# A change to a kernel

A Trainium2 kernel in raw Bass. Each change is traced through the code before it is run; then its result is given, and at the end why.

## The inputs

The reference program's inputs, by name, type and shape:

~~~text
x: float32 [2, 512, 128]
ctx_768: float32 [2, 32, 96]
L0_attn_W_attn: float32 [128, 384]
L0_attn_b_attn: float32 [384]
L0_attn_W_proj: float32 [128, 128]
L0_attn_b_proj: float32 [128]
L0_xattn_Wq: float32 [128, 1024]
L0_xattn_Wk: float32 [96, 1024]
L0_xattn_Wv: float32 [96, 1024]
L0_xattn_Wo: float32 [1024, 128]
L0_xattn_bo: float32 [128]
L0_ffn_router_w: float32 [8, 128]
L0_ffn_gate_w: float32 [8, 352, 128]
L0_ffn_up_w: float32 [8, 352, 128]
L0_ffn_down_w: float32 [8, 128, 352]
~~~

## The kernel

This version passes the check below. Parts that the changes do not touch are left out, as marked.

~~~python
from contextlib import ExitStack
import concourse.bass as bass
from concourse import mybir
F32 = mybir.dt.float32
BF16 = mybir.dt.bfloat16
I32 = mybir.dt.int32
ALU = mybir.AluOpType
ACT = mybir.ActivationFunctionType
AX = mybir.AxisListType
P = 128
B, T, D = 2, 512, 128
QT = T // P
NT = B * QT
H, DH = 16, 8
GH = 4
# ... lines 16 to 22 stand in the diff
XC = XH * XD // P
XS = XH * CT
# ... lines 25 to 35 stand in the diff
    for qt in reversed(range(QT)):
        heads = {3: 1, 2: 1, 1: 2, 0: 2}[qt]
        units += [(qt, j, heads) for j in range(0, GH, heads)]
    return units
def decoder_layer(nc, x, ctx_t, w_attn, b_attn_qk, b_attn_v, w_proj, b_proj, wq_t, wk, wv, wo, bo,
                  router_t, gate_up, down, consts, out):
    units = max_units()
    assert len(units) == UNITS
    with ExitStack() as ctx:
        def sb(name, shape, dt=F32):
# ... lines 46 to 54 stand in the diff
        tile_edges = cst[:, o0:o0 + E * NT].rearrange("p (e k) -> p e k", e=E)
# ... lines 56 to 65 stand in the diff
        b_v_sb = sb("b_v_sb", [P, D])
        w_proj_sb = sb("w_proj_sb", [P, D])
        b_proj_sb = sb("b_proj_sb", [P, D])
# ... lines 69 to 71 left out
        x_sb = sb("x_sb", [P, NT, D])
        xb = sb("xb", [P, NT, D])
        xn = sb("xn", [P, NT, D])
        xn_t = sb("xn_t", [P, B, T])
        stat = sb("stat", [P, 3, NT, 6])
        mv = sb("mv", [P, 3, NT, 2])
        var_eps = sb("var_eps", [P, 3, NT])
        rstd = sb("rstd", [P, 3, NT])
        part = sb("part", [P, 2, 3, B, T], BF16)
        qs = sb("qs", [P, B * H, T], BF16)
        ks = sb("ks", [P, B * H, T], BF16)
        gate_up_sb = qs[:].rearrange("p h t -> p (h t)").bitcast(F32)[:, 0:E * 2 * I]
# ... lines 84 to 93 stand in the diff
        rest = room[:, 2 * B * T:4 * B * T].rearrange("p (w b t) -> p w b t", w=2, b=B)
        o0, n = 4 * B * T, XH * XD
        wk_sb = room[0:CW, o0:o0 + n]
# ... lines 97 to 105 stand in the diff
        k_blk = sb("k_blk", [P, XC, B, 2, CT])
        v_blk = sb("v_blk", [P, XC, B, 2, CT])
        a_sb = sb("a_sb", [P, B, XS])
        bm_sb = sb("bm_sb", [P, B, 4, D])
        tr_sb = sb("tr_sb", [P, 4, P])
        x1 = sb("x1", [P, NT, D])
        x1b = sb("x1b", [P, NT, D])
        xn2 = sb("xn2", [P, 2, D])
        xm = sb("xm", [P, 2, XH])
        xe = sb("xe", [P, 2, XS])
# ... lines 116 to 123 stand in the diff
        chosen = sb("chosen", [P, NT, E])
        chosen_bf = sb("chosen_bf", [P, NT, E], BF16)
        over = sb("over", [P, E, NT])
        expert_tiles = sb("expert_tiles", [P, E])
        zeros_e = sb("zeros_e", [P, E])
        tiles_end = sb("tiles_end", [P, E])
        run_start = sb("run_start", [P, E])
        slot_e = sb("slot_e", [P, NT, E])
        slot_f = sb("slot_f", [P, NT])
        slot = sb("slot", [P, NT], I32)
# ... lines 134 to 150 stand in the diff
            attn_tr attn_t_ready x1_mm x1_ready x1b_ready ln2_stats rstd2 xn2_ready xn2_tr xn2_t_ready
# ... lines 152 to 159 stand in the diff
            return ps[:, n, :]
        S_BANK = (0, 1)
        ST_BANK = (2, 4)
        O_BANK = 6
        MISC = 7
        @block.sync
        def _(sp):
            sp.dma_start(x_sb[:, 0:QT, :], x[0].rearrange("(t p) d -> p t d", p=P)).then_inc(s["x0_in"], 16)
            sp.dma_start(cst[:], consts).then_inc(s["const_in"], 16)
            sp.dma_start(w_attn_sb[:], w_attn).then_inc(s["w_attn_in"], 16)
            sp.dma_start(x_sb[:, QT:NT, :], x[1].rearrange("(t p) d -> p t d", p=P)).then_inc(s["x1_in"], 16)
            sp.dma_start(ctx_sb[:], ctx_t).then_inc(s["ctx_in"], 16)
            sp.dma_start(wk_sb, wk).then_inc(s["wkv_in"], 16)
            sp.dma_start(wv_sb, wv).then_inc(s["wkv_in"], 16)
# ... lines 174 to 197 stand in the diff
            sp.dma_start(gate_up_sb, gate_up).then_inc(s["experts_in"], 16)
            sp.dma_start(down_sb, down).then_inc(s["experts_in"], 16)
            sp.wait_ge(s["scattered"], 16 * NT)
            for n in range(3):
                k = NS // 3
# ... lines 203 to 215 stand in the diff
                return nc.scalar.activation(dst, src, ACT.Copy)
            act.dma_start(b_qk_sb[:], b_attn_qk).then_inc(s["bias_in"], 16)
            act.dma_start(b_v_sb[:], b_attn_v.partition_broadcast(P)).then_inc(s["bias_in"], 16)
            act.dma_start(w_proj_sb[:], w_proj).then_inc(s["proj_in"], 16)
            act.dma_start(b_proj_sb[:], b_proj.partition_broadcast(P)).then_inc(s["xbias_in"], 16)
# ... lines 221 to 236 stand in the diff
                    nc.scalar.activation(full[:, w, b, :], bank(2 + w), ACT.Identity,
                                         bias=b_qk_sb[:, w:w + 1]).then_inc(s["full_ready"], 1)
                    nc.scalar.activation(part[:, w, 0, b, :], bank(2 + w), ACT.Identity,
                                         bias=b_qk_sb[:, w:w + 1]).then_inc(s["hi_ready"], 1)
# ... lines 241 to 246 stand in the diff
                for half in range(2):
                    rows = slice(64 * half, 64 * half + 64)
# ... lines 249 to 254 stand in the diff
                     ps[:, 6 + n, :].rearrange("p (c b j) -> p b c j", c=4, b=B)).then_inc(s["a_read"], 1)
            act.wait_ge(s["bm_mm"], 1)
            copy(bm_sb[:].rearrange("p b c d -> p (b c d)"),
                 ps[:, 4:6, :].rearrange("p a n -> p (a n)")).then_inc(s["bm_read"], 1)
            def o_copy(i):
                act.wait_ge(s["pv_done"], QT * (i + 1))
                if i >= 1:
                    act.wait_ge(s["o_tr"], i)
                copy(o_sb[:, :], bank(O_BANK)).then_inc(s["o_copied"], 1)
# ... lines 264 to 271 stand in the diff
                    act.wait_ge(s["st_ready"], u + 1)
                    if i >= 1:
                        act.wait_ge(s["pv_done"], QT * (i - 1) + kt + 1)
                    bk = ST_BANK[pair]
                    nc.scalar.activation(probs[:, kt, 2 * pair:2 * pair + 2, kt * P:T],
                                         ps[:, bk:bk + 2, kt * P:T], ACT.Exp,
                                         scale=float(DH) ** -0.5).then_inc(s["exp_done"], 1)
# ... lines 279 to 289 left out
            def st_a(t):
                act.wait_ge(s["attn_tr"], t + 1)
                copy(tr_sb[:, 0, :], bank(0)[:, 0:P]).then_inc(s["attn_t_ready"], 1)
            def st_c(t):
                act.wait_ge(s["xn2_tr"], t + 1)
                copy(tr_sb[:, 1, :], bank(1)[:, 0:P]).then_inc(s["xn2_t_ready"], 1)
            def st_d(t):
# ... lines 297 to 299 left out
            def st_e(t):
                act.wait_ge(s["xp_tr"], t + 1)
                if t >= 2:
                    act.wait_ge(s["x2_mm"], t - 1)
# ... lines 304 to 312 stand in the diff
                act.wait_ge(s["routed_tr"], n + 1)
                if n >= 2:
                    act.wait_ge(s["up_mm"], n - 1)
                copy(routed_t[:, n % 2, :], bank(0)[:, 0:P]).then_inc(s["routed_t_ready"], 1)
            def mx_b(n):
                act.wait_ge(s["gate_mm"], n + 1)
                if n >= 2:
                    act.wait_ge(s["hidden_ready"], n - 1)
                nc.scalar.activation(act_gate[:, n % 2, :], bank(1 + n % 2)[:, 0:I], ACT.Silu)\
                    .then_inc(s["silu_done"], 1)
            def mx_c(n):
                act.wait_ge(s["hidden_tr"], n + 1)
                if n >= 2:
                    act.wait_ge(s["y_mm"], n - 1)
                copy(hidden_t[:, n % 2, 0:2, :], bank(5)[:, 0:2 * P].rearrange("p (c q) -> p c q", c=2))
                copy(hidden_t[0:IR, n % 2, 2, :], bank(5)[0:IR, 2 * P:3 * P]).then_inc(s["hidden_t_ready"], 1)
            for step in range(NS + 2):
                for fn, lag in ((mx_a, 0), (mx_b, 1), (mx_c, 2)):
                    if 0 <= step - lag < NS:
                        fn(step - lag)
        @block.gpsimd
# ... lines 334 to 340 stand in the diff
                chain[0] += 1
                ins.then_inc(s["pool_chain"], 1)
                pool.wait_ge(s["pool_chain"], chain[0])
            def inv_std(ln, lo, hi, name):
# ... lines 345 to 347 left out
            for b in range(B):
                pool.wait_ge(s["ln1_stats"], QT * (b + 1))
# ... lines 350 to 354 left out
            pool.wait_ge(s["x0_in"], 16)
            pool.wait_ge(s["x1_in"], 16)
# ... lines 357 to 373 left out
            def st_b(t):
                pool.wait_ge(s["ln2_stats"], t + 1)
                inv_std(1, t, t + 1, "rstd2")
                nc.gpsimd.tensor_tensor(x1b[:, t, :], x1[:, t, :], bo_sb[:], ALU.add).then_inc(s["x1b_ready"], 1)
            def st_d(t):
# ... lines 379 to 381 left out
                nc.gpsimd.tensor_tensor(xp[:, t % 2, :].rearrange("p (h j) -> p h j", h=XH),
                                        xe[:, t % 2, :].rearrange("p (h j) -> p h j", h=XH),
                                        xs_sum[:, t % 2, :].unsqueeze(2).to_broadcast([P, XH, CT]), ALU.mult)\
                    .then_inc(s["xp_ready"], 1)
            def st_e(t):
# ... lines 387 to 406 stand in the diff
            def link(ins):
                chain[0] += 1
                ins.then_inc(s["dve_chain"], 1)
                dve.wait_ge(s["dve_chain"], chain[0])
            v = nc.vector
            def stats(ln, t, src, name):
                link(v.bn_stats(stat[:, ln, t, :], src))
                v.bn_aggr(mv[:, ln, t, :], stat[:, ln, t, :]).then_inc(s[name], 1)
            def normalise(dst, src, ln, t):
                return v.tensor_scalar(dst, src, mv[:, ln, t, 0:1], rstd[:, ln, t:t + 1], ALU.subtract, ALU.mult)
# ... lines 417 to 428 stand in the diff
                    normalise(xn[:, t, :], x_sb[:, t, :], 0, t).then_inc(s["xn_ready"], 1)
            for b in range(B):
                for w in range(2):
                    n = 2 * b + w
                    dve.wait_ge(s["full_ready"], n + 1)
                    dve.wait_ge(s["hi_ready"], n + 1)
                    v.tensor_tensor(rest[:, w, b, :], full[:, w, b, :], part[:, w, 0, b, :], ALU.subtract)\
                        .then_inc(s["rest_ready"], 1)
                for w in range(2):
                    n = 2 * b + w
                    dve.wait_ge(s["mid_ready"], n + 1)
                    dve.wait_ge(s["rest_ready"], n + 1)
                    v.tensor_tensor(part[:, w, 2, b, :], rest[:, w, b, :], part[:, w, 1, b, :], ALU.subtract)\
                        .then_inc(s["low_ready"], 1)
# ... lines 443 to 469 stand in the diff
                link(v.reciprocal(den[:], o[:, :, :, DH]))
                b, g = i // GPB, i % GPB
                v.tensor_tensor(attn[:, b * QT:(b + 1) * QT, GH * g:GH * (g + 1), :], o[:, :, :, 0:DH],
                                den[:].unsqueeze(3).to_broadcast([P, QT, GH, DH]), ALU.mult)\
# ... lines 474 to 485 left out
            def st_b(t):
# ... lines 487 to 492 left out
            def st_c(t):
# ... lines 494 to 498 left out
            def st_d(t):
# ... lines 500 to 507 left out
            def st_d2(t):
# ... lines 509 to 512 left out
            def st_e(t):
                dve.wait_ge(s["x2_mm"], t + 1)
                dve.wait_ge(s["x1b_ready"], t + 1)
                v.tensor_tensor(x2[:, t, :], bank(3)[:, 0:P], x1b[:, t, :], ALU.add).then_inc(s["x2_ready"], 1)
                dve.wait_ge(s["x2_ready"], t + 1)
                stats(2, t, x2[:, t, :], "ln3_stats")
            def st_e2(t):
                dve.wait_ge(s["rstd3"], t + 1)
# ... lines 521 to 527 stand in the diff
            lg = bank(5)[:, 0:NT * E].rearrange("p (t e) -> p t e", t=NT)
            def over_e(ap):
                return ap.unsqueeze(2).to_broadcast([P, NT, E])
# ... lines 531 to 550 left out
            v.tensor_copy(slot[:], slot_f[:]).then_inc(s["slot_ready"], 1)
# ... lines 552 to 558 left out
            def mx_b(n):
                dve.wait_ge(s["silu_done"], n + 1)
                dve.wait_ge(s["up_mm"], n + 1)
                if n >= 2:
                    dve.wait_ge(s["hidden_tr"], n - 1)
                v.tensor_tensor(hidden[:, n % 2, :], bank(3 + n % 2)[:, 0:I], act_gate[:, n % 2, :], ALU.mult)\
# ... lines 565 to 613 stand in the diff
                if c % 4 == 3:
                    last.then_inc(s["a_mm"], 1)
            pe.wait_ge(s["vt_read"], 2)
            for b in range(B):
                for c in range(XC):
                    rows = slice(64 * (c % 2), 64 * (c % 2) + 64)
                    last = mm(ps[rows, 4 + b, (c // 2) * D:(c // 2 + 1) * D],
                              v_blk[:, c, b].rearrange("p h j -> p (h j)"), wo_sb[:, c, :])
            last.then_inc(s["bm_mm"], 1)
            def scores(i, lo, hi):
                for u in range(lo, hi):
                    qt, j0, heads = units[u]
                    w = (qt + 1) * P
                    n = UNITS * i + u
                    if n >= 2:
                        pe.wait_ge(s["unit_read"], n - 1)
                    for j in range(heads):
                        hh = GH * i + j0 + j
                        o = bank(S_BANK[u % 2])[:, j * w:(j + 1) * w]
                        mm(o, qs[0:SC, hh, qt * P:(qt + 1) * P], ks[0:SC, hh, 0:w], stop=False)
                        last = mm(o[:, qt * P:w], ident_bf, causal_bf, start=False)
                    last.then_inc(s["unit_ready"], 1)
            def max_transposes(i):
                pe.wait_ge(s["mparts_ready"], i + 1)
# ... lines 638 to 658 stand in the diff
                if kt == 0 and i >= 1:
                    pe.wait_ge(s["o_copied"], i)
                for j in range(GH):
                    last = mm(ps[VW * j:VW * (j + 1), O_BANK, kt * P:T], vg[:, kt, j, :], probs[:, kt, j, kt * P:T],
                              start=(kt == 0), stop=(kt == QT - 1))
                last.then_inc(s["pv_done"], 1)
            def o_transposes(i):
                pe.wait_ge(s["o_copied"], i + 1)
                pe.wait_ge(s["m_t_ready"], min(i + 3, NG))
                if i >= 1:
                    pe.wait_ge(s["attn_ready"], i)
                for qt in range(QT):
                    last = nc.tensor.transpose(bank(MISC)[:, qt * P:(qt + 1) * P], o_sb[:, qt * P:(qt + 1) * P], ident)
# ... lines 672 to 731 stand in the diff
                mm(bank(6 + t % 2), tr_sb[:, 1, :], a_sb[:, t // QT, :]).then_inc(s["xs_mm"], 1)
            def st_e(t):
                pe.wait_ge(s["xp_ready"], t + 1)
                if t >= 1:
                    pe.wait_ge(s["xp_t_ready"], t)
# ... lines 737 to 742 stand in the diff
                for c in range(4):
                    last = mm(bank(3)[:, 0:D], xp_t[:, t % 2, c * P:(c + 1) * P], bm_sb[:, t // QT, c, :],
                              start=(c == 0), stop=(c == 3))
# ... lines 746 to 761 stand in the diff
            pe.wait_ge(s["xsub_ready"], NT)
            for t in range(NT):
                last = mm(bank(6)[:, 0:E], ones_bf[:], chosen_bf[:, t, :], start=(t == 0), stop=(t == NT - 1))
            mm(bank(7)[:, 0:NT * E], before_bf, chosen_bf[:].rearrange("p t e -> p (t e)"), stop=False)
            for back in range(1, NT):
                last = mm(bank(7)[:, back * E:NT * E], ones_bf[:],
                          chosen_bf[:, 0:NT - back].rearrange("p t e -> p (t e)"), start=False, stop=(back == NT - 1))
            last.then_inc(s["counts_mm"], 1)
            pe.wait_ge(s["experts_in"], 32)
            pe.wait_ge(s["experts_known"], 1)
            def mx_a(n):
# ... lines 773 to 779 stand in the diff
                if n >= 2:
                    pe.wait_ge(s["silu_done"], n - 1)
                mm(bank(1 + n % 2)[:, 0:I], routed_t[:, n % 2, :], gate_up_sb[:, bass.ds(off, I)])\
                    .then_inc(s["gate_mm"], 1)
                if n >= 2:
                    pe.wait_ge(s["hidden_ready"], n - 1)
                mm(bank(3 + n % 2)[:, 0:I], routed_t[:, n % 2, :], gate_up_sb[:, bass.ds(off + I, I)])\
                    .then_inc(s["up_mm"], 1)
            def mx_c(n):
                pe.wait_ge(s["hidden_ready"], n + 1)
                if n >= 1:
                    pe.wait_ge(s["hidden_t_ready"], n)
# ... lines 792 to 809 left out
def kernel(**inputs):
# ... lines 811 to 815 left out
    consts = _np.zeros((P, CONST_W), _np.float32)
    r = _np.arange(P)
    consts[:, 0:P] = r[:, None] == r[None, :]
    consts[:, P:2 * P] = _np.where(r[None, :] <= r[:, None], 0.0, -1e30)
    consts[:, 2 * P:3 * P] = r[:, None] < r[None, :]
    o0 = 3 * P
# ... lines 822 to 828 stand in the diff
    arrays = {
        "x": a["x"],
        "ctx_t": a["ctx_768"].transpose(2, 0, 1).reshape(CW, B * CT),
# ... lines 832 to 857 left out
~~~

## The check

Each version is built for the chip and then run in the instruction-level simulator with its race detector on. The run must end, and the outputs must be finite and agree with the reference within bounds. A version can fail by a data race, a semaphore race, a deadlock, NaN or inf, wrong values, a read of memory that it has not written, or a refusal by the build. The simulator fills memory that was never written with NaN and refuses most reads of bytes that still belong to an earlier tile. The race detector takes semaphore waits and drains, with what follows from them, as order. Queue order serves between TensorE's matmuls and transposes, except in the row-tile case below; on another engine it does not order a compute instruction's write after an earlier compute instruction's read, whatever the distance. It also counts as data races, when nothing orders them, two engines on one PSUM bank and 32-partition quadrant, reads included; two matmuls from different row tiles of one tiling mode into one bank and quadrant; and two Pool instructions in which different Q7 cores both read or both write the same 16 partitions, the cores being counted from each operand's start partition. A wait on an engine's compute instruction covers its earlier compute instructions. Most reads of SBUF or PSUM bytes last written under another tensor's name are refused, padding included.

## Change 1, to the kernel above

~~~diff
--- before.py
+++ after.py
@@ -16,7 +16,8 @@
 NG = B * H // GH
 GPB = H // GH
 SC = 9 * DH
-SA = SC + 3
+MP = 2
+SA = SC + MP
 VW = 32
 CT, CW = 32, 96
 XH, XD = 16, 64
@@ -25,11 +26,13 @@
 E, I = 8, 352
 IC = 3
 IR = I - 2 * P
+PW = 2 * D + 1
 NS = (NT * P + E * (P - 1)) // P
+YB = 4
 EPS = 1e-5
 UNITS = 12
 KU = 2 * QT
-CONST_W = 3 * P + E * NT + NS * E + E
+CONST_W = 3 * P + E * NT + NS * E + E + NT
 SPLIT = {"q": 0, "k": 1}
 def max_units():
     units = []
@@ -46,9 +49,9 @@
             return ctx.enter_context(nc.sbuf_tensor(name, shape, dt))
         def sem(name):
             return ctx.enter_context(nc.semaphore(name))
-        parts_dram = nc.dram_tensor("parts_dram", (B, 2, 3, P, T), BF16, kind="Internal").ap()
-        routed_dram = nc.dram_tensor("routed_dram", (NS * P, D), F32, kind="Internal").ap()
-        expert_out_dram = nc.dram_tensor("expert_out_dram", (NS * P, D), F32, kind="Internal").ap()
+        q_parts_dram = nc.dram_tensor("q_parts_dram", (B, H, 3, DH, T), BF16, kind="Internal").ap()
+        k_parts_dram = nc.dram_tensor("k_parts_dram", (B, H, 5, DH, T), BF16, kind="Internal").ap()
+        routed_dram = nc.dram_tensor("routed_dram", (NS * P, PW), F32, kind="Internal").ap()
         cst = sb("cst", [P, CONST_W])
         ident = cst[:, 0:P]
         o0 = 3 * P
@@ -56,10 +59,11 @@
         o0 += E * NT
         tile_index = cst[:, o0:o0 + NS * E].rearrange("p (s e) -> p s e", s=NS)
         first_rank = cst[:, o0 + NS * E:o0 + NS * E + E]
+        token_number = cst[:, CONST_W - NT:CONST_W]
         cbf = sb("cbf", [P, 3 * P], BF16)
         ident_bf, causal_bf, before_bf = cbf[:, 0:P], cbf[:, P:2 * P], cbf[:, 2 * P:3 * P]
         ones_bf = sb("ones_bf", [P, P], BF16)
-        ones_row = sb("ones_row", [3, T], BF16)
+        ones_row = sb("ones_row", [MP, T], BF16)
         neg_half = sb("neg_half", [P, NT])
         w_attn_sb = sb("w_attn_sb", [P, 3 * D])
         b_qk_sb = sb("b_qk_sb", [P, 2])
@@ -84,10 +88,9 @@
         down_sb = ks[:].rearrange("p h t -> p (h t)").bitcast(F32)[:, 0:E * IC * D]
         v_sb = sb("v_sb", [P, NT, H, DH])
         vg = sb("vg", [P, QT, GH, VW])
-        mx = sb("mx", [P, QT, GH])
-        mrest = sb("mrest", [P, QT, GH])
-        mparts = sb("mparts", [P, QT, 3, GH], BF16)
-        m_t = sb("m_t", [3 * GH, T], BF16)
+        mx = sb("mx", [P, 2, QT, GH])
+        mparts = sb("mparts", [P, QT, MP, GH], BF16)
+        m_t = sb("m_t", [MP * GH, T], BF16)
         probs = sb("probs", [P, QT, GH, T])
         room = probs[:].rearrange("p a h t -> p (a h t)")
         full = room[:, 0:2 * B * T].rearrange("p (w b t) -> p w b t", w=2, b=B)
@@ -97,9 +100,11 @@
         wv_sb = room[0:CW, o0 + n:o0 + 2 * n]
         wq_sb = room[:, o0 + 2 * n:o0 + 3 * n].rearrange("p (c d) -> p c d", c=XC)
         wo_sb = room[:, o0 + 3 * n:o0 + 4 * n].rearrange("p (c d) -> p c d", c=XC)
-        routed = room[:, 0:NS * D].rearrange("p (n d) -> p n d", n=NS)
-        y_back = room[:, NS * D:(NS + NT) * D].rearrange("p (n d) -> p n d", n=NT)
-        res = room[:, (NS + NT) * D:(NS + 2 * NT) * D].rearrange("p (n d) -> p n d", n=NT)
+        routed = room[:, 0:NS * PW].rearrange("p (n w) -> p n w", n=NS)
+        o0 = NS * PW
+        y_sb = room[:, o0:o0 + YB * D].rearrange("p (n d) -> p n d", n=YB)
+        o0 += YB * D
+        hidden_t = room[:, o0:o0 + 2 * IC * P].rearrange("p (n c q) -> p n c q", n=2, c=IC)
         o_sb = sb("o_sb", [P, T])
         attn = sb("attn", [P, NT, H, DH])
         den = sb("den", [P, QT, GH])
@@ -116,8 +121,9 @@
         xp = sb("xp", [P, 2, XS])
         xs_sum = sb("xs_sum", [P, 2, XH])
         xp_t = sb("xp_t", [P, 2, XS])
-        x2 = sb("x2", [P, NT, D])
-        xn3 = sb("xn3", [P, NT, D])
+        row = sb("row", [P, NT, PW])
+        xn3, x2 = row[:, :, 0:D], row[:, :, D:2 * D]
+        row_token = row[:, :, 2 * D].bitcast(I32)
         logit_max = sb("logit_max", [P, NT])
         first = sb("first", [P, NT, E])
         first_max = sb("first_max", [P, NT])
@@ -134,17 +140,15 @@
         past = sb("past", [P, NS, E])
         tile_expert_f = sb("tile_expert_f", [P, 2, NS])
         tile_expert = sb("tile_expert", [P, 2, NS], I32)
-        zeros_x = sb("zeros_x", [P, D])
+        empty_row = sb("empty_row", [P, PW])
         routed_t = sb("routed_t", [P, 2, P])
         act_gate = sb("act_gate", [P, 2, I])
         hidden = sb("hidden", [P, 2, I])
-        hidden_t = sb("hidden_t", [P, 2, IC, P])
-        y_sb = sb("y_sb", [P, 2, D])
         ps = ctx.enter_context(nc.psum_tensor("ps", [P, 8, T], F32))
-        names = """x0_in x1_in w_attn_in bias_in const_in ctx_in wkv_in wqo_in proj_in xbias_in router_in experts_in
+        names = """x0_in x1_in ln1_sums w_attn_in bias_in const_in ctx_in wkv_in wqo_in proj_in xbias_in router_in experts_in
             const_ready ones_ready dve_chain act_chain pool_chain pe_chain
             ln1_stats rstd1 xn_ready xn_tr xn_t_ready qk_mm qk_read v_mm v_ready
-            full_ready hi_ready rest_ready mid_ready low_ready parts_out0 parts_out1 stack0_in stack1_in ones_in
+            full_ready hi_ready rest_ready mid_ready low_ready parts_out0 parts_out1 stack0_first stack0_in stack1_first stack1_in ones_in
             kt_mm kt_read vt_mm vt_read kv_blk_zero a_mm a_read bm_mm bm_read
             unit_ready unit_read mparts_ready m_tr m_t_ready m_rows_even m_rows_odd
             st_ready exp_done masked v_copied pv_done o_copied o_tr attn_ready
@@ -152,8 +156,8 @@
             xs_mm xs_taken xsub_ready xexp_done xinv_ready xp_ready xp_tr xp_t_ready x2_mm x2_ready
             ln3_stats rstd3 xn3_ready xn3_tr xn3_t_ready logits_mm chosen_ready counts_mm counts_read slot_ready
             experts_known zero_ready zero_out scattered routed_in routed_tr routed_t_ready
-            gate_mm up_mm silu_done hidden_ready hidden_tr hidden_t_ready y_mm y_ready y_out0 y_out1 gathered
-            res_ready out_done vg_ready xb_ready""".split()
+            gate_mm up_mm silu_done hidden_ready hidden_tr hidden_t_ready y_mm y_ready out_done0 out_done1 out_done2 out_done3
+            tokens_ready vg_ready xb_ready""".split()
         s = {n: sem(n) for n in names}
         block = ctx.enter_context(nc.Block())
         def bank(n):
@@ -174,24 +178,25 @@
             sp.dma_start(wq_sb, wq_t.rearrange("(c p) d -> p c d", p=P)).then_inc(s["wqo_in"], 16)
             sp.dma_start(wo_sb, wo.rearrange("(c p) d -> p c d", p=P)).then_inc(s["wqo_in"], 16)
             for b in range(B):
-                out_sem, in_sem = s[f"parts_out{b}"], s[f"stack{b}_in"]
-                sp.wait_ge(s["hi_ready"], 2 * b + 2)
-                sp.dma_start(parts_dram[b, :, 0].rearrange("s p t -> p s t"), part[:, :, 0, b, :]).then_inc(out_sem, 16)
-                sp.wait_ge(s["mid_ready"], 2 * b + 2)
-                sp.dma_start(parts_dram[b, :, 1].rearrange("s p t -> p s t"), part[:, :, 1, b, :]).then_inc(out_sem, 16)
-                sp.wait_ge(s["low_ready"], 2 * b + 2)
-                sp.dma_start(parts_dram[b, :, 2].rearrange("s p t -> p s t"), part[:, :, 2, b, :]).then_inc(out_sem, 16)
-                sp.wait_ge(out_sem, 48)
-                for j in range(9):
-                    rows = slice(j * DH, (j + 1) * DH)
-                    hs = slice(b * H, (b + 1) * H)
-                    sp.dma_start(qs[rows, hs, :],
-                                 parts_dram[b, 0, j // 3].rearrange("(h d) t -> d h t", d=DH)).then_inc(in_sem, 16)
-                    sp.dma_start(ks[rows, hs, :],
-                                 parts_dram[b, 1, j % 3].rearrange("(h d) t -> d h t", d=DH)).then_inc(in_sem, 16)
+                out_sem = s[f"parts_out{b}"]
+                for p, ready in enumerate(("hi_ready", "mid_ready", "low_ready")):
+                    for w, dst, places in ((0, q_parts_dram, (p,)), (1, k_parts_dram, (p, p + 3)[:2 if p < 2 else 1])):
+                        sp.wait_ge(s[ready], 2 * b + w + 1)
+                        for place in places:
+                            sp.dma_start(dst[b, :, place], part[:, w, p, b, :]).then_inc(out_sem, 16)
+                sp.wait_ge(out_sem, 16 * 8)
+                for h0, h1, in_sem in ((0, GH, s[f"stack{b}_first"]), (GH, H, s[f"stack{b}_in"])):
+                    for r in range(3):
+                        rows, hs = slice(r * 3 * DH, (r + 1) * 3 * DH), slice(b * H + h0, b * H + h1)
+                        sp.dma_start(qs[rows, hs, :],
+                                     q_parts_dram[b, h0:h1].rearrange("h c d t -> (c d) h t"))\
+                            .then_inc(in_sem, 16)
+                        sp.dma_start(ks[rows, hs, :],
+                                     k_parts_dram[b, h0:h1, r:r + 3].rearrange("h c d t -> (c d) h t"))\
+                            .then_inc(in_sem, 16)
             for i in range(NG):
                 sp.wait_ge(s["m_t_ready"], i + 1)
-                for c in range(3):
+                for c in range(MP):
                     sp.dma_start(qs[SC + c:SC + c + 1, GH * i:GH * (i + 1), :],
                                  m_t[GH * c:GH * (c + 1), :]).then_inc(s["m_rows_odd" if i % 2 else "m_rows_even"], 16)
             sp.wait_ge(s["st_ready"], KU * NG)
@@ -203,13 +208,6 @@
                 sp.dma_start(routed[:, n * k:(n + 1) * k, :],
                              routed_dram[n * k * P:(n + 1) * k * P].rearrange("(s p) d -> p s d", p=P))\
                     .then_inc(s["routed_in"], 16)
-            for n in range(NS):
-                sp.wait_ge(s["y_ready"], n + 1)
-                sp.dma_start(expert_out_dram[n * P:(n + 1) * P], y_sb[:, n % 2, :]).then_inc(s[f"y_out{n % 2}"], 16)
-            for n in range(NT):
-                sp.wait_ge(s["res_ready"], n + 1)
-                sp.dma_start(out[n // QT, (n % QT) * P:(n % QT + 1) * P, :], res[:, n, :]).then_inc(s["out_done"], 16)
-            sp.wait_ge(s["out_done"], 16 * NT)
         @block.scalar
         def _(act):
             def copy(dst, src):
@@ -221,16 +219,15 @@
             act.dma_start(bo_sb[:], bo.partition_broadcast(P)).then_inc(s["xbias_in"], 16)
             act.dma_start(router_sb[:], router_t).then_inc(s["router_in"], 16)
             act.wait_ge(s["ones_ready"], 1)
-            act.dma_start(ks[SC:SA, :, :], ones_row[:, :].unsqueeze(1).to_broadcast([3, B * H, T]))\
+            act.dma_start(ks[SC:SA, :, :], ones_row[:, :].unsqueeze(1).to_broadcast([MP, B * H, T]))\
                 .then_inc(s["ones_in"], 16)
-            act.wait_ge(s["zero_ready"], 1)
+            act.wait_ge(s["zero_ready"], 2)
             act.dma_start(routed_dram.rearrange("(s p) d -> p s d", p=P),
-                          zeros_x[:, :].unsqueeze(1).to_broadcast([P, NS, D])).then_inc(s["zero_out"], 16)
-            for b in range(B):
+                          empty_row[:, :].unsqueeze(1).to_broadcast([P, NS, PW])).then_inc(s["zero_out"], 16)
+            def qk_parts(b):
                 act.wait_ge(s["xn_tr"], b + 1)
                 copy(xn_t[:, b, :], bank(b)).then_inc(s["xn_t_ready"], 1)
-            act.wait_ge(s["bias_in"], 32)
-            for b in range(B):
+                act.wait_ge(s["bias_in"], 32)
                 for w in range(2):
                     n = 2 * b + w
                     act.wait_ge(s["qk_mm"], n + 1)
@@ -241,6 +238,7 @@
                 for w in range(2):
                     act.wait_ge(s["rest_ready"], 2 * b + w + 1)
                     copy(part[:, w, 1, b, :], rest[:, w, b, :]).then_inc(s["mid_ready"], 1)
+            qk_parts(0)
             act.wait_ge(s["kv_blk_zero"], 2)
             for w, (mm, read, blk) in enumerate((("kt_mm", "kt_read", k_blk), ("vt_mm", "vt_read", v_blk))):
                 act.wait_ge(s[mm], 1)
@@ -249,6 +247,7 @@
                     last = copy(blk[rows, :, :, half, :],
                                 ps[rows, 4 + w, :].rearrange("p (c b j) -> p c b j", c=XC, b=B))
                     last.then_inc(s[read], 1)
+            qk_parts(1)
             for n in range(2):
                 act.wait_ge(s["a_mm"], n + 1)
                 copy(a_sb[:, :, n * 256:(n + 1) * 256].rearrange("p b (c j) -> p b c j", c=4),
@@ -264,8 +263,8 @@
             def m_copy(i):
                 act.wait_ge(s["m_tr"], i + 1)
                 if i >= 1:
-                    act.wait_ge(s["m_rows_even" if i % 2 else "m_rows_odd"], 48 * ((i - 1) // 2 + 1))
-                copy(m_t[:, :], bank(MISC)[0:3 * GH, 0:T // 2].bitcast(BF16)).then_inc(s["m_t_ready"], 1)
+                    act.wait_ge(s["m_rows_even" if i % 2 else "m_rows_odd"], 16 * MP * ((i - 1) // 2 + 1))
+                copy(m_t[:, :], bank(MISC)[0:MP * GH, 0:T // 2].bitcast(BF16)).then_inc(s["m_t_ready"], 1)
             def exps(i, kt):
                 for pair in range(2):
                     u = KU * i + 2 * kt + pair
@@ -304,9 +303,9 @@
                 copy(xp_t[:, t % 2, :], bank(4)).then_inc(s["xp_t_ready"], 1)
             def st_f(t):
                 act.wait_ge(s["xn3_tr"], t + 1)
-                copy(tr_sb[:, 2, :], bank(1)[:, P:2 * P]).then_inc(s["xn3_t_ready"], 1)
-            for step in range(NT + 3):
-                for fn, lag in ((st_a, 0), (st_c, 0), (st_d, 1), (st_e, 2), (st_f, 3)):
+                copy(tr_sb[:, 2, :], bank(0)[:, P:2 * P]).then_inc(s["xn3_t_ready"], 1)
+            for step in range(NT + 4):
+                for fn, lag in ((st_a, 0), (st_e, 3), (st_c, 1), (st_f, 4), (st_d, 2)):
                     if 0 <= step - lag < NT:
                         fn(step - lag)
             def mx_a(n):
@@ -334,7 +333,8 @@
         def _(pool):
             nc.gpsimd.memset(ones_row[:], 1.0).then_inc(s["ones_ready"], 1)
             nc.gpsimd.memset(neg_half[:], -0.5).then_inc(s["pool_chain"], 1)
-            nc.gpsimd.memset(zeros_x[:], 0.0).then_inc(s["zero_ready"], 1)
+            nc.gpsimd.memset(empty_row[:, 0:2 * D], 0.0).then_inc(s["zero_ready"], 1)
+            nc.gpsimd.memset(empty_row[:, 2 * D:PW].bitcast(I32), 2 * NT * P).then_inc(s["zero_ready"], 1)
             pool.wait_ge(s["pool_chain"], 1)
             chain = [1]
             def link(ins):
@@ -387,20 +387,23 @@
                 pool.wait_ge(s["ln3_stats"], t + 1)
                 inv_std(2, t, t + 1, "rstd3")
             for step in range(NT + 3):
-                for fn, lag in ((st_b, 0), (st_d, 1), (st_e, 2)):
+                for fn, lag in ((st_b, 0), (st_d, 2), (st_e, 3)):
                     if 0 <= step - lag < NT:
                         fn(step - lag)
             pool.wait_ge(s["slot_ready"], 1)
             pool.wait_ge(s["zero_out"], 16)
             for t in range(NT):
                 nc.gpsimd.indirect_dma_start(routed_dram, bass.IndirectOffsetOnAxis(ap=slot[:, t:t + 1], axis=0),
-                                             xn3[:, t, :], None).then_inc(s["scattered"], 16)
-            pool.wait_ge(s["y_out0"], 16 * ((NS + 1) // 2))
-            pool.wait_ge(s["y_out1"], 16 * (NS // 2))
-            for t in range(NT):
-                nc.gpsimd.indirect_dma_start(y_back[:, t, :], None, expert_out_dram,
-                                             bass.IndirectOffsetOnAxis(ap=slot[:, t:t + 1], axis=0))\
-                    .then_inc(s["gathered"], 16)
+                                             row[:, t, :], None).then_inc(s["scattered"], 16)
+            for n in range(NS):
+                pool.wait_ge(s["y_ready"], n + 1)
+                nc.gpsimd.indirect_dma_start(
+                    out.rearrange("b t d -> (b t) d"),
+                    bass.IndirectOffsetOnAxis(ap=routed[:, n, 2 * D:PW].bitcast(I32), axis=0),
+                    y_sb[:, n % YB, :], None, bounds_check=NT * P - 1, oob_is_err=False)\
+                    .then_inc(s[f"out_done{n % YB}"], 16)
+            for k in range(YB):
+                pool.wait_ge(s[f"out_done{k}"], 16 * len(range(k, NS, YB)))
         @block.vector
         def _(dve):
             chain = [0]
@@ -417,12 +420,16 @@
             for b in range(B):
                 dve.wait_ge(s[f"x{b}_in"], 16)
                 for t in range(b * QT, (b + 1) * QT):
-                    stats(0, t, x_sb[:, t, :], "ln1_stats")
-            dve.wait_ge(s["const_in"], 16)
-            v.memset(ones_bf[:], 1.0)
-            v.tensor_copy(cbf[:], cst[:, 0:3 * P]).then_inc(s["const_ready"], 1)
-            v.memset(zeros_e[:], 0.0)
-            for b in range(B):
+                    v.bn_stats(stat[:, 0, t, :], x_sb[:, t, :]).then_inc(s["ln1_sums"], 1)
+                for t in range(b * QT, (b + 1) * QT):
+                    dve.wait_ge(s["ln1_sums"], t + 1)
+                    v.bn_aggr(mv[:, 0, t, :], stat[:, 0, t, :]).then_inc(s["ln1_stats"], 1)
+                if b == 0:
+                    v.memset(ones_bf[:], 1.0)
+                    v.memset(zeros_e[:], 0.0)
+                    dve.wait_ge(s["const_in"], 16)
+                    v.tensor_copy(cbf[:], cst[:, 0:3 * P]).then_inc(s["const_ready"], 1)
+                    v.tensor_copy(row_token, token_number)
                 dve.wait_ge(s["rstd1"], b + 1)
                 dve.wait_ge(s["ln1_stats"], QT * (b + 1))
                 for t in range(b * QT, (b + 1) * QT):
@@ -443,27 +450,27 @@
                 dve.wait_ge(s["v_mm"], b + 1)
                 dve.wait_ge(s["bias_in"], 32)
                 v.tensor_tensor(v_sb[:, b * QT:(b + 1) * QT, :, :].rearrange("p t h d -> p t (h d)"),
-                                ps[:, 1, :].rearrange("p (t n) -> p t n", t=QT),
+                                ps[:, 6 + b, :].rearrange("p (t n) -> p t n", t=QT),
                                 b_v_sb[:, :].unsqueeze(1).to_broadcast([P, QT, D]), ALU.add)\
                     .then_inc(s["v_ready"], 1)
             def maxima(i, lo, hi):
+                if lo == 0 and i >= 2:
+                    dve.wait_ge(s["mparts_ready"], i - 1)
                 for u in range(lo, hi):
                     qt, j, heads = units[u]
                     dve.wait_ge(s["unit_ready"], UNITS * i + u + 1)
                     w = (qt + 1) * P
-                    v.tensor_reduce(mx[:, qt, j:j + heads],
+                    v.tensor_reduce(mx[:, i % 2, qt, j:j + heads],
                                     bank(S_BANK[u % 2])[:, 0:heads * w].rearrange("p (h k) -> p h k", h=heads),
                                     AX.X, ALU.max).then_inc(s["unit_read"], 1)
             def max_parts(i):
                 dve.wait_ge(s["unit_read"], UNITS * (i + 1))
                 if i >= 1:
                     dve.wait_ge(s["m_tr"], i)
-                hi, mid, low = (mparts[:, :, c, :] for c in range(3))
-                link(v.tensor_scalar(hi, mx[:], -1.0, None, ALU.mult))
-                link(v.scalar_tensor_tensor(out=mrest[:], in0=mx[:], scalar=-1.0, in1=hi, op0=ALU.mult,
-                                            op1=ALU.subtract))
-                link(v.tensor_copy(mid, mrest[:]))
-                v.tensor_tensor(low, mrest[:], mid, ALU.subtract).then_inc(s["mparts_ready"], 1)
+                hi, low = mparts[:, :, 0, :], mparts[:, :, 1, :]
+                link(v.tensor_scalar(hi, mx[:, i % 2], -1.0, None, ALU.mult))
+                v.scalar_tensor_tensor(out=low, in0=mx[:, i % 2], scalar=-1.0, in1=hi, op0=ALU.mult,
+                                       op1=ALU.subtract).then_inc(s["mparts_ready"], 1)
             def attn_out(i):
                 dve.wait_ge(s["o_tr"], i + 1)
                 o = bank(MISC).rearrange("p (t h w) -> p t h w", t=QT, h=GH)
@@ -521,7 +528,7 @@
                 dve.wait_ge(s["ln3_stats"], t + 1)
                 normalise(xn3[:, t, :], x2[:, t, :], 2, t).then_inc(s["xn3_ready"], 1)
             for step in range(NT + 4):
-                for fn, lag in ((st_b, 0), (st_c, 0), (st_d, 1), (st_d2, 1), (st_e, 2), (st_e2, 2)):
+                for fn, lag in ((st_c, 1), (st_e2, 4), (st_d, 2), (st_b, 0), (st_d2, 2), (st_e, 3)):
                     if 0 <= step - lag < NT:
                         fn(step - lag)
             dve.wait_ge(s["logits_mm"], NT)
@@ -565,49 +572,48 @@
                     .then_inc(s["hidden_ready"], 1)
             def mx_d(n):
                 dve.wait_ge(s["y_mm"], n + 1)
-                if n >= 2:
-                    dve.wait_ge(s[f"y_out{n % 2}"], 16 * (n // 2))
-                v.tensor_copy(y_sb[:, n % 2, :], bank(6 + n % 2)[:, 0:D]).then_inc(s["y_ready"], 1)
+                if n == 0:
+                    dve.wait_ge(s["routed_in"], 16 * 3)
+                if n >= YB:
+                    dve.wait_ge(s[f"out_done{n % YB}"], 16 * (n // YB))
+                v.tensor_tensor(y_sb[:, n % YB, :], bank(6 + n % 2)[:, 0:D], routed[:, n, D:2 * D], ALU.add)\
+                    .then_inc(s["y_ready"], 1)
             for step in range(NS + 3):
                 for fn, lag in ((mx_b, 1), (mx_d, 3)):
                     if 0 <= step - lag < NS:
                         fn(step - lag)
-            dve.wait_ge(s["gathered"], 16 * NT)
-            for t in range(NT):
-                v.tensor_tensor(res[:, t, :], x2[:, t, :], y_back[:, t, :], ALU.add).then_inc(s["res_ready"], 1)
         @block.tensor
         def _(pe):
             def mm(o, lhs, rhs, start=True, stop=True):
                 return nc.tensor.matmul(o, lhs, rhs, start=start, stop=stop)
+            pe.wait_ge(s["const_in"], 16)
+            def qkv(b):
+                for t in range(QT):
+                    n = b * QT + t
+                    pe.wait_ge(s["xn_ready"], n + 1)
+                    last = nc.tensor.transpose(bank(b)[:, t * P:(t + 1) * P], xn[:, n, :], ident)
+                last.then_inc(s["xn_tr"], 1)
+                pe.wait_ge(s["w_attn_in"], 16)
+                pe.wait_ge(s["xn_t_ready"], b + 1)
+                for w in range(2):
+                    if b >= 1:
+                        pe.wait_ge(s["hi_ready"], w + 1)
+                    mm(bank(2 + w), w_attn_sb[:, w * D:(w + 1) * D], xn_t[:, b, :]).then_inc(s["qk_mm"], 1)
+                for t in range(QT):
+                    last = mm(bank(6 + b)[:, t * D:(t + 1) * D], xn_t[:, b, t * P:(t + 1) * P],
+                              w_attn_sb[:, 2 * D:3 * D])
+                last.then_inc(s["v_mm"], 1)
+            qkv(0)
             pe.wait_ge(s["ctx_in"], 16)
             pe.wait_ge(s["wkv_in"], 32)
             for w, (name, wt) in enumerate((("kt_mm", wk_sb), ("vt_mm", wv_sb))):
                 for c in range(XC):
                     last = mm(bank(4 + w)[:, c * B * CT:(c + 1) * B * CT], wt[:, c * P:(c + 1) * P], ctx_sb[:])
                 last.then_inc(s[name], 1)
-            pe.wait_ge(s["const_in"], 16)
-            for b in range(B):
-                for t in range(QT):
-                    n = b * QT + t
-                    pe.wait_ge(s["xn_ready"], n + 1)
-                    last = nc.tensor.transpose(bank(b)[:, t * P:(t + 1) * P], xn[:, n, :], ident)
-                last.then_inc(s["xn_tr"], 1)
-            pe.wait_ge(s["w_attn_in"], 16)
-            for b in range(B):
-                pe.wait_ge(s["xn_t_ready"], b + 1)
-                for w in range(2):
-                    if b >= 1:
-                        pe.wait_ge(s["hi_ready"], w + 1)
-                    mm(bank(2 + w), w_attn_sb[:, w * D:(w + 1) * D], xn_t[:, b, :]).then_inc(s["qk_mm"], 1)
-                if b >= 1:
-                    pe.wait_ge(s["v_ready"], b)
-                else:
-                    pe.wait_ge(s["xn_t_ready"], 2)
-                for t in range(QT):
-                    last = mm(bank(1)[:, t * D:(t + 1) * D], xn_t[:, b, t * P:(t + 1) * P], w_attn_sb[:, 2 * D:3 * D])
-                last.then_inc(s["v_mm"], 1)
+            qkv(1)
             pe.wait_ge(s["wqo_in"], 32)
             pe.wait_ge(s["kt_read"], 2)
+            pe.wait_ge(s["v_ready"], B)
             for c in range(XC):
                 last = mm(bank(6 + c // 4)[:, (c % 4) * P:(c % 4 + 1) * P], wq_sb[:, c, :],
                           k_blk[:, c].rearrange("p b h j -> p (b h j)"))
@@ -638,21 +644,20 @@
                 if i >= 3:
                     pe.wait_ge(s["attn_ready"], i - 2)
                 for qt in range(QT):
-                    last = nc.tensor.transpose(bank(MISC)[0:3 * GH, qt * P // 2:(qt + 1) * P // 2].bitcast(BF16),
+                    last = nc.tensor.transpose(bank(MISC)[0:MP * GH, qt * P // 2:(qt + 1) * P // 2].bitcast(BF16),
                                                mparts[:, qt].rearrange("p c h -> p (c h)"), ident_bf)
                 last.then_inc(s["m_tr"], 1)
-            def scores_t(i, kt):
-                if kt == 0:
-                    pe.wait_ge(s["m_rows_odd" if i % 2 else "m_rows_even"], 48 * (i // 2 + 1))
-                for pair in range(2):
-                    u = KU * i + 2 * kt + pair
-                    if u >= 2:
-                        pe.wait_ge(s["exp_done"], u - 1)
-                    for j in range(2):
-                        hh = GH * i + 2 * pair + j
-                        last = mm(bank(ST_BANK[pair] + j)[:, kt * P:T], ks[0:SA, hh, kt * P:(kt + 1) * P],
-                                  qs[0:SA, hh, kt * P:T])
-                    last.then_inc(s["st_ready"], 1)
+            def scores_t(i, kt, pair):
+                if kt == 0 and pair == 0:
+                    pe.wait_ge(s["m_rows_odd" if i % 2 else "m_rows_even"], 16 * MP * (i // 2 + 1))
+                u = KU * i + 2 * kt + pair
+                if u >= 2:
+                    pe.wait_ge(s["exp_done"], u - 1)
+                for j in range(2):
+                    hh = GH * i + 2 * pair + j
+                    last = mm(bank(ST_BANK[pair] + j)[:, kt * P:T], ks[0:SA, hh, kt * P:(kt + 1) * P],
+                              qs[0:SA, hh, kt * P:T])
+                last.then_inc(s["st_ready"], 1)
             def weighted(i, kt):
                 pe.wait_ge(s["masked"], KU * i + 2 * kt + 2)
                 pe.wait_ge(s["vg_ready"], QT * i + kt + 1)
@@ -672,60 +677,56 @@
                 last.then_inc(s["o_tr"], 1)
             pe.wait_ge(s["const_ready"], 1)
             pe.wait_ge(s["v_ready"], B)
-            pe.wait_ge(s["stack0_in"], 16 * 18)
+            pe.wait_ge(s["stack0_first"], 16 * 6)
             pe.wait_ge(s["a_read"], 2)
             scores(0, 0, UNITS)
             max_transposes(0)
+            pe.wait_ge(s["stack0_in"], 16 * 6)
             scores(1, 0, UNITS)
             pe.wait_ge(s["ones_in"], 16)
             pe.wait_ge(s["bm_read"], 1)
             for i in range(NG + 1):
                 if i + 2 == GPB:
-                    pe.wait_ge(s["stack1_in"], 16 * 18)
-                if i < NG:
-                    scores_t(i, 0)
-                if i >= 1:
-                    weighted(i - 1, QT - 1)
-                if i + 2 < NG:
-                    scores(i + 2, 0, 3)
-                if i + 1 < NG:
-                    max_transposes(i + 1)
-                if i < NG:
-                    scores_t(i, 1)
-                    weighted(i, 0)
-                if i + 2 < NG:
-                    scores(i + 2, 3, 6)
-                if i >= 1:
-                    o_transposes(i - 1)
-                if i < NG:
-                    scores_t(i, 2)
-                    weighted(i, 1)
-                if i + 2 < NG:
-                    scores(i + 2, 6, 9)
-                if i < NG:
-                    scores_t(i, 3)
-                    weighted(i, 2)
-                if i + 2 < NG:
-                    scores(i + 2, 9, UNITS)
+                    pe.wait_ge(s["stack1_first"], 16 * 6)
+                    pe.wait_ge(s["stack1_in"], 16 * 6)
+                for kt in range(QT):
+                    if i < NG:
+                        scores_t(i, kt, 0)
+                    if i + 2 < NG:
+                        scores(i + 2, 3 * kt, 3 * kt + 1)
+                    if i < NG:
+                        scores_t(i, kt, 1)
+                    if i + 2 < NG:
+                        scores(i + 2, 3 * kt + 1, 3 * kt + 2)
+                    if kt >= 1 and i < NG:
+                        weighted(i, kt - 1)
+                    if kt == 0 and i >= 1:
+                        weighted(i - 1, QT - 1)
+                    if kt == 0 and i + 1 < NG:
+                        max_transposes(i + 1)
+                    if kt == 1 and i >= 1:
+                        o_transposes(i - 1)
+                    if i + 2 < NG:
+                        scores(i + 2, 3 * kt + 2, 3 * kt + 3)
             pe.wait_ge(s["proj_in"], 16)
             def st_a(t):
                 if t == 0:
                     pe.wait_ge(s["attn_ready"], NG)
-                if t >= 1:
-                    pe.wait_ge(s["attn_t_ready"], t)
+                if t >= 5:
+                    pe.wait_ge(s["xn3_t_ready"], t - 4)
                 nc.tensor.transpose(bank(0)[:, 0:P], attn[:, t].rearrange("p h d -> p (h d)"), ident)\
                     .then_inc(s["attn_tr"], 1)
+            def st_a2(t):
                 pe.wait_ge(s["attn_t_ready"], t + 1)
                 if t >= 1:
                     pe.wait_ge(s["x1_ready"], t)
                 mm(bank(2)[:, 0:D], tr_sb[:, 0, :], w_proj_sb[:]).then_inc(s["x1_mm"], 1)
             def st_c(t):
                 pe.wait_ge(s["xn2_ready"], t + 1)
-                if t >= 4:
-                    pe.wait_ge(s["xn3_t_ready"], t - 3)
                 if t >= 1:
                     pe.wait_ge(s["xn2_t_ready"], t)
                 nc.tensor.transpose(bank(1)[:, 0:P], xn2[:, t % 2, :], ident).then_inc(s["xn2_tr"], 1)
+            def st_c2(t):
                 pe.wait_ge(s["xn2_t_ready"], t + 1)
                 if t >= 2:
                     pe.wait_ge(s["xsub_ready"], t - 1)
@@ -737,6 +738,7 @@
                 for c in range(4):
                     last = nc.tensor.transpose(bank(4)[:, c * P:(c + 1) * P], xp[:, t % 2, c * P:(c + 1) * P], ident)
                 last.then_inc(s["xp_tr"], 1)
+            def st_e2(t):
                 pe.wait_ge(s["xp_t_ready"], t + 1)
                 if t >= 1:
                     pe.wait_ge(s["x2_ready"], t)
@@ -746,16 +748,18 @@
                 last.then_inc(s["x2_mm"], 1)
             def st_f(t):
                 pe.wait_ge(s["xn3_ready"], t + 1)
-                pe.wait_ge(s["xn2_t_ready"], min(t + 4, NT))
+                pe.wait_ge(s["attn_t_ready"], min(t + 5, NT))
                 if t >= 1:
                     pe.wait_ge(s["xn3_t_ready"], t)
-                nc.tensor.transpose(bank(1)[:, P:2 * P], xn3[:, t, :], ident).then_inc(s["xn3_tr"], 1)
+                nc.tensor.transpose(bank(0)[:, P:2 * P], xn3[:, t, :], ident).then_inc(s["xn3_tr"], 1)
+            def st_f2(t):
                 pe.wait_ge(s["xn3_t_ready"], t + 1)
                 if t == 0:
                     pe.wait_ge(s["router_in"], 16)
                 mm(bank(5)[:, t * E:(t + 1) * E], tr_sb[:, 2, :], router_sb[:]).then_inc(s["logits_mm"], 1)
-            for step in range(NT + 3):
-                for fn, lag in ((st_a, 0), (st_c, 0), (st_e, 2), (st_f, 3)):
+            for step in range(NT + 4):
+                for fn, lag in ((st_a, 0), (st_e, 3), (st_c, 1), (st_f, 4),
+                                (st_a2, 0), (st_e2, 3), (st_c2, 1), (st_f2, 4)):
                     if 0 <= step - lag < NT:
                         fn(step - lag)
             pe.wait_ge(s["chosen_ready"], 1)
@@ -773,7 +777,7 @@
                 pe.wait_ge(s["routed_in"], 16 * 3)
                 if n >= 1:
                     pe.wait_ge(s["routed_t_ready"], n)
-                nc.tensor.transpose(bank(0)[:, 0:P], routed[:, n, :], ident).then_inc(s["routed_tr"], 1)
+                nc.tensor.transpose(bank(0)[:, 0:P], routed[:, n, 0:D], ident).then_inc(s["routed_tr"], 1)
             def mx_b(n):
                 off = pe.value_load(tile_expert[0:1, 0, n:n + 1], min_val=0, max_val=(E - 1) * 2 * I)
                 pe.wait_ge(s["routed_t_ready"], n + 1)
@@ -822,7 +826,8 @@
     consts[:, o0:o0 + E * NT] = _np.tile(P * _np.arange(NT), E)
     o0 += E * NT
     consts[:, o0:o0 + NS * E] = _np.repeat(_np.arange(NS), E)
-    consts[:, o0 + NS * E:] = E - _np.arange(E)
+    consts[:, o0 + NS * E:o0 + NS * E + E] = E - _np.arange(E)
+    consts[:, CONST_W - NT:] = P * _np.arange(NT)[None, :] + r[:, None]
     down = a["L0_ffn_down_w"].transpose(0, 2, 1)
     down = _np.concatenate([down, _np.zeros((E, IC * P - I, D), down.dtype)], axis=1)
     b_attn = a["L0_attn_b_attn"]
~~~

### Trace

1. The hunks, in order.
- Constants: `MP = 2`, `SA = 74`, `PW = 257`, `YB = 4`, and `CONST_W` grows by NT.
- DRAM: `q_parts_dram` (3 places) and `k_parts_dram` (5 places) replace `parts_dram`. `routed_dram` rows become 257 wide and `expert_out_dram` goes.
- SBUF: `mx` gets two slots and `mrest` goes. `routed`, `y_sb` and `hidden_t` are views of `room`; `row` holds `xn3`, `x2` and a token; `empty_row` replaces `zeros_x`.
- Semaphores: `ln1_sums`, `stack{b}_first` and `out_done0..3` are added; `y_out*`, `gathered` and `res_ready` go.
- SP: fewer stack loads, two `m_t` rows, no output stores.
- ACT: `qk_parts(b)` brackets the K/V copies; tail lags change.
- Pool: marked empty rows; a scatter straight to `out`.
- DVE: split statistics, V from bank 6+b, two-part maxima, new lags, residual added in `mx_d`.
- PE: `qkv(b)`, finer interleaving of scores, split tail stages, xn3 transposes in bank 0.
- Host: token numbers in `consts`.

2. Room. NS = 2040//128 = 15. `routed` takes 3855 floats, `y_sb` ends at 4367 and `hidden_t` at 5135, below 8192. All are views of `probs`, so the tensor name stays one. The SP loads of `routed` follow `scattered`, hence the whole attention. SBUF does not grow: `hidden_t`, `y_sb` and `mrest` left it, while `row` adds 32 bytes over `x2` and `xn3` and `mx` a slot of 64.

3. Front end. Is there a cycle between ACT and PE? PE runs `qkv(0)`, the K/V products in banks 4 and 5, then `qkv(1)`. ACT runs `qk_parts(0)`, the K/V copies, `qk_parts(1)`. `qk_parts(0)` waits `rest_ready` 2. DVE reaches those subtractions after both normalisations, which need only x, constants and `rstd1`. The copies need `vt_mm`, issued before `qkv(1)`; its `xn_t_ready` 2 comes from ACT after the copies. No cycle is seen.

4. Its PSUM banks. For b=1, `pe.wait_ge(s["hi_ready"], w + 1)` guards banks 2 and 3; the hi activation is the later of the two reads of each. V now occupies banks 6 and 7, which the A products overwrite after `pe.wait_ge(s["v_ready"], B)`. Scores use banks 0 and 1 after both `xn_t_ready`. `scores_t` meets banks 2 to 5 after `a_read` and `bm_read`, which follow `qk_parts(1)` on ACT. `v_ready` B also follows DVE's last reads of `rest` and `full`, before probabilities overwrite that room. Closed.

5. Statistics. Each `bn_stats` raises `ln1_sums`, and each `bn_aggr` waits for t+1. `normalise` still waits `rstd1` and `ln1_stats`. `ones_bf` precedes `const_ready` on DVE, and that increment covers it.

6. Parts. For p=0,1,2 the k places are (0,3), (1,4), (2): three q and five k stores, 8×16 = 128, matching `16 * 8`. Each store waits `ready` at 2b+w+1, reached for exactly that w. Slices r:r+3 read parts 012, 120, 201 against q parts 012: all nine products once. Rows are 24 at 0, 24 and 48; c and d merge because c steps DH*T. Is the destination [16,8,512] against a source [128,512] refused? The unchanged `m_t` DMA already pairs [1,4,512] with [4,512], so sides of different shape but equal count can be accepted. Each stack semaphore gets 6×16. `scores(0)` uses heads 0 to 3 only, covered by `stack0_first`; `stack1_*` are waited at i=2, before `scores(4)`.

7. Maxima in two parts. Transposes give 8 rows in order (c,h), and `m_t` is sent as two 4-row groups. Each group i adds 32, so `16 * MP * (...)` agrees. Can increments of i=2 meet the wait for i=0? `m_copy(1)` waits `m_rows_even` 32 before group 2 can exist, so no. The dropped third part only perturbs the softmax shift, which cancels in the division. `low` reads `mx[:, i % 2]` with no link afterwards; `maxima(i)` for i≥2 waits `mparts_ready` i−1, which is `max_parts(i-2)` finishing. The write after read is ordered.

8. Attention order. Iteration i, kt=0 issues `scores_t` pair 0, unit 0, pair 1, unit 1, `weighted(i-1,3)`, `max_transposes(i+1)`, unit 2. Unit n needs only unit n−2 read. The DVE loop is left out. In the earlier PE order `o_transposes` came after unit 5, whose issue needed the maximum of unit 3, so DVE cannot hold `attn_out(i-1)` ahead of that. At kt=1 units 3 and 4 need units 1 and 2, so `o_transposes` is still reached, and unit 5 follows it. At kt=2 unit 6 needs unit 4, available after `o_tr`. `weighted(i,0)` waits `o_copied` i, produced from `pv_done` 4i at kt=0. At i=8 only `weighted(7,3)` and `o_transposes(7)` remain. No cycle is visible.

9. Tail, step s. PE takes a(s), e(s−3), c(s−1), f(s−4), then a2, e2, c2, f2. `st_e(s-3)` needs Pool `st_d(s-3)`, from step s−1. `st_c(s-1)` and `st_f(s-4)` need DVE `st_c` and `st_e2`, the first two of its step; these need Pool results of step s−1. DVE `st_b(s)` comes after them and awaits a2(s). ACT's order a, e, c, f matches PE's, and `st_d(s-2)` needs DVE's third call, fed by c2 of step s−1. Pool's b, d, e match DVE's b, d2, e. Lag 4 ends at step 11 and Pool's lag 3 at step 10, both inside their ranges.

10. Bank 0 shared by attention and xn3. `st_a(5)` waits `xn3_t_ready` 1, so `st_f(0)` has been read. `st_f(0)` waits `attn_t_ready` 5, so `st_a(4)` has been read; the last, `st_f(7)`, waits 8. For t<5, `st_a2(t-1)` already waited for the earlier copy. ACT overwrites `tr_sb` slots 0, 1 and 2 only after a transpose that follows the earlier matmul on PE; the check lets that wait cover earlier instructions. No collision.

11. Rows and tokens. DVE writes `row_token` after `const_in`; the scatter follows `slot_ready`, a later DVE increment. `empty_row` has two memsets and ACT waits `zero_ready` 2. Token 128t+p equals the flattened (b t) row. Padding holds integer 2048, above `bounds_check` 1023, so `oob_is_err=False` skips it. Real tokens are distinct and fill all 1024 rows.

12. Output. `mx_d` reads one PSUM input and `routed` after 48 on `routed_in`. For n=4 it waits `out_done0` 16; n=8 waits 32; n=14 waits `out_done2` 48. Scatter n cannot be issued before that wait, so no other increments can meet it. Final waits are 64, 64, 64, 48, matching 4, 4, 4, 3 scatters. Are the scatters to one tensor, unordered with one another, a race? Their accepted rows differ, as those of the `routed_dram` scatters do. The Trainium skill requires indices unique within one indirect scatter; accepted tokens are.

13. Nothing found is a fault. The riskiest new access is the scatter from `y_sb[:, n % YB, :]` to `out`, closed by `dve.wait_ge(s[f"out_done{n % YB}"], 16 * (n // YB))` and the index bound. What stays open is the unseen DVE and ACT attention loops. The forecast is a pass.

Verdict before the run: it passes the check (chance of passing: 82 in 100).

### Result

The version passed the check.

## Why change 1 passed

A near version failed with a semaphore race:

~~~text
SemaphoreRace: PE (I-1854) waits for semaphore $135 stack0_in >= 96, which can be met by SP (I-76) (incremented it to 16), SP (I-77) (incremented it to 32), SP (I-78) (incremented it to 48), SP (I-79) (incremented it to 64), SP (I-80) (incremented it to 80), SP (I-81) (incremented it to 96) and also by SP (I-82) (incremented it to 112), SP (I-83) (incremented it to 128), SP (I-84) (incremented it to 144), SP (I-85) (incremented it to 160), SP (I-86) (incremented it to 176), SP (I-87) (incremented it to 192): on hardware the wait may pass after either.
~~~

From that version to this one (the hunks that bear on the fault; one other is left out):

~~~diff
--- before.py
+++ after.py
@@ -149,5 +149,5 @@
             const_ready ones_ready dve_chain act_chain pool_chain pe_chain
             ln1_stats rstd1 xn_ready xn_tr xn_t_ready qk_mm qk_read v_mm v_ready
-            full_ready hi_ready rest_ready mid_ready low_ready parts_out0 parts_out1 stack0_in stack1_in ones_in
+            full_ready hi_ready rest_ready mid_ready low_ready parts_out0 parts_out1 stack0_first stack0_in stack1_first stack1_in ones_in
             kt_mm kt_read vt_mm vt_read kv_blk_zero a_mm a_read bm_mm bm_read
             unit_ready unit_read mparts_ready m_tr m_t_ready m_rows_even m_rows_odd
@@ -179,5 +179,5 @@
             sp.dma_start(wo_sb, wo.rearrange("(c p) d -> p c d", p=P)).then_inc(s["wqo_in"], 16)
             for b in range(B):
-                out_sem, in_sem = s[f"parts_out{b}"], s[f"stack{b}_in"]
+                out_sem = s[f"parts_out{b}"]
                 for p, ready in enumerate(("hi_ready", "mid_ready", "low_ready")):
                     for w, dst, places in ((0, q_parts_dram, (p,)), (1, k_parts_dram, (p, p + 3)[:2 if p < 2 else 1])):
@@ -186,5 +186,5 @@
                             sp.dma_start(dst[b, :, place], part[:, w, p, b, :]).then_inc(out_sem, 16)
                 sp.wait_ge(out_sem, 16 * 8)
-                for h0, h1 in ((0, GH), (GH, H)):
+                for h0, h1, in_sem in ((0, GH, s[f"stack{b}_first"]), (GH, H, s[f"stack{b}_in"])):
                     for r in range(3):
                         rows, hs = slice(r * 3 * DH, (r + 1) * 3 * DH), slice(b * H + h0, b * H + h1)
@@ -678,9 +678,9 @@
             pe.wait_ge(s["const_ready"], 1)
             pe.wait_ge(s["v_ready"], B)
-            pe.wait_ge(s["stack0_in"], 16 * 6)
+            pe.wait_ge(s["stack0_first"], 16 * 6)
             pe.wait_ge(s["a_read"], 2)
             scores(0, 0, UNITS)
             max_transposes(0)
-            pe.wait_ge(s["stack0_in"], 16 * 12)
+            pe.wait_ge(s["stack0_in"], 16 * 6)
             scores(1, 0, UNITS)
             pe.wait_ge(s["ones_in"], 16)
~~~

The easiest place to break is the early start on batch 0. SP issues twelve stack loads per batch with no wait among them, six for heads 0 to 3 and six for heads 4 to 15, and `scores(0, 0, UNITS)` may begin after only the first six. The line that keeps this right is `for h0, h1, in_sem in ((0, GH, s[f"stack{b}_first"]), (GH, H, s[f"stack{b}_in"])):`. Each semaphore then receives exactly 6 × 16 = 96, so `pe.wait_ge(s["stack0_first"], 16 * 6)` can be met only when all six loads it stands for have landed, and `stack0_in` at 96 likewise.

The near version used one `in_sem` for all twelve loads and waited for `16 * 6`, later `16 * 12`. Its message names that wait: `stack0_in >= 96` can be met by I-76 to I-81 and also by I-82 to I-87, which carry it to 192.

The deciding rule comes from the message, and the Trainium skill's DMA page agrees: engines finish independently, so when DMAs in flight share a semaphore, later completions can fill an earlier count. On a chip (not run), scores could likely read `qs` or `ks` rows that had not landed.

The trace in hindsight. The forecast was right. Step 6 decided the place where the near version failed: it counted 6×16 for each stack semaphore and tied `scores(0)` to `stack0_first`, though it did not say that a shared count would race. Step 13 named the output scatter as the riskiest access instead. Step 7's reason for the `m_rows_even` wait holds: ACT waits in `m_copy(1)` until group 0 has landed, and group 2's loads come after it. PE's own wait in `scores_t(0, 0, 0)` also comes before `max_transposes(1)` on PE, and group 2's loads depend on that. Step 8 rested on left-out ACT and DVE attention loops; the pass settles its doubt about a deadlock there in the simulator, and step 12's about the unordered scatters to `out` for the race detector.

To carry over. When a change lets a consumer start after part of a group of DMAs in flight together, check that the part has its own semaphore and that the wait equals that semaphore's full count at that point; a partial threshold on a shared one can be met by the later loads.
